# A change to a kernel

A Trainium2 kernel in raw Bass. Each change is traced through the code before it is run; then its result is given, and at the end why.

## The inputs

The reference program's inputs, by name, type and shape:

~~~text
x: float32 [32, 128, 128]
cond_256: float32 [32, 32]
cond_64: float32 [32, 64]
L0_cond_input_basis: float32 [32, 128]
L0_cond_mode_to_rank: float32 [32, 64]
L0_cond_output_basis: float32 [64, 128]
L0_attn_W_q: float32 [128, 128]
L0_attn_W_k: float32 [128, 128]
L0_attn_W_v: float32 [128, 128]
L0_attn_W_o: float32 [128, 128]
L0_attn_gn_weight: float32 [128]
L0_attn_gn_bias: float32 [128]
L0_cond2_rms_w: float32 [128]
L0_cond2_wg_W: float32 [128, 8]
L0_cond2_wg_b: float32 [8]
L0_cond2_gg_W: float32 [32, 8]
L0_cond2_gg_b: float32 [8]
L0_cond2_W1: float32 [8, 128, 256]
L0_cond2_b1: float32 [8, 256]
L0_cond2_W2: float32 [8, 256, 256]
L0_cond2_b2: float32 [8, 256]
L0_cond2_W3: float32 [8, 256, 128]
L0_cond2_b3: float32 [8, 128]
L0_ffn_w_gate: float32 [8, 128]
L0_ffn_W1: float32 [8, 128, 512]
L0_ffn_b1: float32 [8, 512]
L0_ffn_W2: float32 [8, 512, 128]
L0_ffn_b2: float32 [8, 128]
L1_cond_Wqkv: float32 [384, 128]
L1_cond_bqkv: float32 [384]
L1_cond_Wout: float32 [128, 128]
L1_cond_bout: float32 [128]
L1_cond_Wc1: float32 [128, 160]
L1_cond_bc1: float32 [128]
L1_cond_Wc2: float32 [16, 128]
L1_cond_bc2: float32 [16]
L1_cond_We1: float32 [128, 32]
L1_cond_be1: float32 [128]
L1_cond_We2: float32 [128, 128]
L1_cond_be2: float32 [128]
L1_cond_ln_g: float32 [128]
L1_cond_ln_b: float32 [128]
L1_attn_Wq: float32 [128, 1024]
L1_attn_Wk: float32 [128, 1024]
L1_attn_Wv: float32 [128, 1024]
L1_attn_Wb: float32 [128, 8]
L1_attn_Wa: float32 [128, 8]
L1_attn_A_log: float32 [8]
L1_attn_dt_bias: float32 [8]
L1_attn_Wg: float32 [128, 1024]
L1_attn_o_norm_w: float32 [128]
L1_attn_Wo: float32 [1024, 128]
L1_attn_W_fc: float32 [128, 512]
L1_attn_W_proj: float32 [512, 128]
L1_cond2_q_right: float32 [4, 32]
L1_cond2_spectral_gate: float32 [1, 1, 1, 32]
L1_ffn_W_in: float32 [128, 512]
L1_ffn_b_in: float32 [512]
L1_ffn_W_out: float32 [512, 128]
L1_ffn_b_out: float32 [128]
~~~

## The kernel

This version passes the check below. Parts that the changes do not touch are left out, as marked.

~~~python
from contextlib import ExitStack
import concourse.bass as bass
import numpy as np
from concourse import mybir
B = 32
T = 128
D = 128
GB = 4
GROUPS = B // GB
GT = GB * T
NE = 8
HALVES = 2
# ... lines 13 to 24 left out
    def turn(self, it, per_turn, before=0):
# ... lines 26 to 30 left out
class Memory:
# ... lines 32 to 37 left out
    def sb(self, name, shape, dt=F32):
        return self.ctx.enter_context(self.nc.sbuf_tensor(f"{self.stage}_{name}", shape, dt))
    def ps(self, name, shape, dt=F32):
        return self.ctx.enter_context(self.nc.psum_tensor(f"{self.stage}_{name}", shape, dt))
    def sem(self, name):
        self.sems.append(self.nc.alloc_semaphore(f"{self.stage}_{name}"))
# ... lines 44 to 173 left out
def mixing_basis(nc, w, c, dram, start_loads):
    K, R = 32, 64
    with ExitStack() as ctx:
# ... lines 177 to 200 left out
        with nc.Block() as block:
            @block.sync
            def _(sp):
# ... lines 204 to 208 left out
            def _(pool):
                nc.gpsimd.memset(c["none"][:], 0.0).then_inc(emptied, 1)
            @block.scalar
            def _(act):
# ... lines 213 to 218 left out
            def _(pe):
# ... lines 220 to 232 left out
            def _(dve):
# ... lines 234 to 240 left out
                ch.link(nc.vector.scalar_tensor_tensor(a[0:R, :], w["ident"][0:R, 0:R], 1e-4, gram_ps[:], ALU.mult, ALU.add))
# ... lines 242 to 248 left out
                def eliminate(turn):
                    col = [bass.ds(turn * 2 + j, 1) for j in range(2)]
                    nc.vector.tensor_tensor(diag[:], w["ident"][0:R, 0:R].unsqueeze(1).to_broadcast([R, 2, R]),
# ... lines 252 to 269 left out
                nc.vector.tensor_tensor(diag[:, 0, :], w["ident"][0:R, 0:R], cols[0:R, :], ALU.mult).then_inc(picked, 1)
# ... lines 271 to 279 left out
def retention(nc, w, c, dram, landed):
# ... lines 281 to 283 left out
    with ExitStack() as ctx:
# ... lines 285 to 326 left out
        with nc.Block() as block:
            @block.sync
            def _(sp):
# ... lines 330 to 333 left out
            def _(pool):
# ... lines 335 to 366 left out
            def _(pe):
# ... lines 368 to 422 left out
                def turns(n):
                    pe.wait_ge(x1_kept, n + 1)
                    for b in range(GB):
                        last = nc.tensor.transpose(tb[:, b * T:(b + 1) * T], xT[:, n, b * T:(b + 1) * T], w["ident"][:])
# ... lines 427 to 483 left out
            def _(act):
# ... lines 485 to 541 left out
            def _(dve):
# ... lines 543 to 679 left out
def tiles_first(nc, m, w, c, dram, E2, loaded_2):
    HT, XR, WR, AR, YS = 2, 4, 5, 6, 3
# ... lines 682 to 714 left out
    def tensor(pe):
        def turn(t):
# ... lines 717 to 719 left out
            for j in range(2):
                last = nc.tensor.transpose(xT_ps[t % 2][:, j * 128:(j + 1) * 128], xg[:, t % XR, j, 0:D], w["ident"][:])
# ... lines 722 to 811 left out
def field_basis(nc, m, w, c, dram, banks):
# ... lines 813 to 834 left out
    def tensor(pe):
# ... lines 836 to 841 left out
        nc.tensor.transpose(fpT_ps[:], fp[:], w["ident"][0:B, 0:B]).then_inc(turned, 1)
# ... lines 843 to 886 left out
def combine_first(nc, m, w, c, dram, loaded_2, banks, stored, YS):
# ... lines 888 to 908 left out
    def tensor(pe):
        def turn(u):
# ... lines 911 to 913 left out
            for b in range(GB):
                last = nc.tensor.transpose(turn_ps[u % 2][:, b * T:(b + 1) * T], g["pairs"][:, u % PR, b, 0, 0:D], w["ident"][:])
# ... lines 916 to 977 left out
def experts_first(nc, w, c, dram, E2, loaded_2):
    with ExitStack() as ctx:
# ... lines 980 to 982 left out
        with nc.Block() as block:
            @block.sync
            def _(sp):
# ... lines 986 to 988 left out
            def _(pe):
# ... lines 990 to 992 left out
            def _(act):
# ... lines 994 to 996 left out
            def _(dve):
# ... lines 998 to 1000 left out
            def _(pool):
                tile_gpsimd(pool)
                mix_gpsimd(pool)
def tiles_second(nc, m, w, c, dram):
    HT, XR, WR, AR, YS = 4, 4, 4, 6, 3
# ... lines 1006 to 1020 left out
    turned, x_kept, staged, h_made, h_kept, y_made, y_kept = (
        m.sem(s) for s in ("turned", "x_kept", "staged", "h_made", "h_kept", "y_made", "y_kept"))
# ... lines 1023 to 1033 left out
    def tensor(pe):
        def turn(t):
# ... lines 1036 to 1038 left out
            for j in range(2):
                last = nc.tensor.transpose(xT_ps[t % 2][:, j * 128:(j + 1) * 128], xg[:, t % XR, j, 0:D], w["ident"][:])
            last.then_inc(turned, 1)
        def first_layer(t):
            pe.wait_ge(x_kept, t + 1)
            pe.wait_ge(staged, t + 1)
            for i in range(HT):
                if t >= 2:
                    pe.wait_ge(h_kept, HT * (t - 2) + i // 2 * 2 + 2)
                nc.tensor.matmul(hidden(t, i), F1(t, i), xT[:, t % 2, :], start=True, stop=True).then_inc(h_made, 1)
        def second_layer(t):
            if t >= 2:
                pe.wait_ge(y_kept, t - 1)
            for j in range(2):
                for k in range(HT):
                    if j == 0:
                        pe.wait_ge(h_kept, HT * t + k + 1)
# ... lines 1056 to 1065 left out
    def scalar(act):
        for t in range(TILES):
            if t >= 2:
                act.wait_ge(y_made, t - 1)
            for i in range(HT):
                act.wait_ge(h_made, HT * t + i // 2 * 2 + 2)
                nc.scalar.activation(h[:, t % 2, i, :], hidden(t, i), ACT.Gelu, bias=b1(t, i)).then_inc(h_kept, 1)
# ... lines 1073 to 1107 left out
def combine_second(nc, m, w, c, dram, turn_ps, stored, YS):
# ... lines 1109 to 1131 left out
    def tensor(pe):
        for u in range(GROUPS):
# ... lines 1134 to 1136 left out
            for b in range(GB):
                last = nc.tensor.transpose(turn_ps[u % 2][:, b * T:(b + 1) * T], rows[:, u % 2, b, :], w["ident"][:])
# ... lines 1139 to 1157 left out
def experts_second(nc, w, c, dram):
    with ExitStack() as ctx:
# ... lines 1160 to 1162 left out
        with nc.Block() as block:
            @block.sync
            def _(sp):
# ... lines 1166 to 1168 left out
            def _(pe):
# ... lines 1170 to 1172 left out
            def _(act):
                tile_scalar(act)
            @block.vector
            def _(dve):
# ... lines 1177 to 1179 left out
            def _(pool):
                tile_gpsimd(pool)
def field_attention(nc, w, c, dram):
# ... lines 1183 to 1185 left out
    with ExitStack() as ctx:
# ... lines 1187 to 1230 left out
        names = ("primed q_made q_kept k_made k_kept km_made v_made v_kept vm_made c1_kept t_made t_kept z_made z_kept z_exp coh_kept "
                 "s_made peak exps rz_made fe_made f_made f_kept turned pt_kept y_made y_kept o_made a_kept sq_kept ms_made "
                 "ba_kept r_made dg_made rt_made h_kept scaled z_sized ba_exp one_kept ln_kept g_kept al_exp al_turned al_out "
# ... lines 1234 to 1239 left out
        with nc.Block() as block:
            @block.sync
            def _(sp):
                def store_before(u, slot):
                    sp.wait_ge(s["a_kept"], u + 1)
                    sp.dma_start(dram["aT"][slot, :, :].squeeze(0), aT[:]).then_inc(s["a_stored"], 16)
                    sp.wait_ge(s["h_kept"], u + 1 + H0)
# ... lines 1247 to 1275 left out
            def _(pool):
# ... lines 1277 to 1307 left out
                def root(u):
# ... lines 1309 to 1311 left out
                    nc.gpsimd.tensor_tensor(dg[:], w["ident"][:].unsqueeze(1).to_broadcast([128, GB, T]),
# ... lines 1313 to 1339 left out
            def _(pe):
# ... lines 1341 to 1370 left out
                def turn(n, slot, i):
                    pe.wait_ge(s["exps"], n * HQ + i + 1 + EXPS0)
                    pe.wait_ge(s["pt_kept"], n * HQ + i - 1 + TURNED0)
                    for k in range(HQ):
                        last = nc.tensor.transpose(pt_ps[i % 2][:, k, :], p[:, slot, i * HQ + k, :], w["ident"][:])
# ... lines 1376 to 1384 left out
                def turn_factors(u, h):
                    pe.wait_ge(s["fe_made"], u * GB + 1 + FE0)
                    for b in range(GB):
                        last = nc.tensor.transpose(xa[:, b * T:(b + 1) * T], fe[:, h, b, :, :].rearrange("p h d -> p (h d)"), w["ident"][:])
# ... lines 1389 to 1403 left out
                def alpha_turn():
                    pe.wait_ge(s["al_exp"], 1)
                    for g in range(GROUPS):
                        bank = y_ps if g < GROUPS // 2 else xa
                        at = g % (GROUPS // 2) * T
                        last = nc.tensor.transpose(bank[0:GB * GH, at:at + T], al[:, g, :, :].rearrange("p b h -> p (b h)"), w["ident"][:])
# ... lines 1410 to 1417 left out
                with pe.Fori(0, TURNS) as it:
                    for half in range(2):
                        u = it * 2 + half
                        for b in range(GB):
# ... lines 1422 to 1425 left out
                            if b == 0:
                                pe.wait_ge(s["v_kept"], u + 1)
                                pe.wait_ge(s["h_kept"], u + H0)
# ... lines 1429 to 1467 left out
                pe.wait_ge(s["h_kept"], GROUPS + H0)
# ... lines 1469 to 1474 left out
                pe.wait_ge(s["h_kept"], GROUPS + 1 + H0)
                alpha_turn()
            @block.scalar
            def _(act):
# ... lines 1479 to 1544 left out
            def _(dve):
# ... lines 1546 to 1590 left out
                def norm(u):
                    dve.wait_ge(s["rt_made"], u + 1)
                    dve.wait_ge(s["h_stored"], u * 16 + 16)
                    nc.vector.tensor_tensor(hT[:], xa[:], aT[:], ALU.mult).then_inc(s["h_kept"], 1)
# ... lines 1595 to 1624 left out
                dve.sem_inc(s["h_kept"], H0)
# ... lines 1626 to 1673 left out
def delta_rule(nc, w, dram, x3, late, start_late, late_in):
    H, HH = 8, 4
# ... lines 1676 to 1679 left out
    HT, Q = 4, 32
# ... lines 1681 to 1687 left out
    with ExitStack() as ctx:
# ... lines 1689 to 1696 left out
        kq = x3[:].rearrange("p g t -> p (g t)").rearrange("p (a h t) -> p a h t", a=2, h=H)
# ... lines 1698 to 1728 left out
        x_ps = [m.ps(f"xp{i}", [128, HH, 2 * T]) for i in range(2)]
        z_ps = [m.ps(f"zp{i}", [128, HH, T]) for i in range(2)]
        n_ps = m.ps("np", [128, GT])
        w_ps = m.ps("wp", [128, HH, T])
# ... lines 1733 to 1759 left out
        heads = [slice(i * HH, (i + 1) * HH) for i in range(2)]
# ... lines 1761 to 1768 left out
        with nc.Block() as block:
            @block.sync
            def _(sp):
# ... lines 1772 to 1890 left out
            def _(pe):
# ... lines 1892 to 1896 left out
                def project_kq(p, units):
                    for u in units:
# ... lines 1899 to 1903 left out
                        ps = x_ps[h // HH][:, h % HH, :]
# ... lines 1905 to 1927 left out
                def key_products(p, i):
                    for j, h in enumerate(range(i * HH, (i + 1) * HH)):
                        last = nc.tensor.matmul(x_ps[i][:, j, :], kq[:, p.half, h, 0:T], kq[:, p.half, h, :], start=True, stop=True)
                    last.then_inc(s["kkq_made"], 1)
                def invert(r, i):
                    for j, h in enumerate(range(i * HH, (i + 1) * HH)):
# ... lines 1934 to 1939 left out
                def project_v(r, i):
# ... lines 1941 to 1943 left out
                    nc.tensor.matmul(z_ps[i][:].rearrange("p h t -> p (h t)"), hv[:, r.half, :], w["dWv"][:, i * GT:(i + 1) * GT],
                                     start=True, stop=True).then_inc(s["v_made"], 1)
                def solve(r, wave):
# ... lines 1947 to 1956 left out
                    for j in range(2):
                        for pair, g in pieces(wave):
                            h = 2 * pair + j
                            last = nc.tensor.matmul(z_ps[h // HH][g * BL:(g + 1) * BL, h % HH, :], ct[:, h, g * BL:(g + 1) * BL], sv[:, h, :],
                                                    start=True, stop=True)
                    last.then_inc(s["z_made"], 1)
                def attend(r, i):
                    pe.wait_ge(s["z_kept"], r.n * SOLVED[-1] + (SOLVED[-1] if i else SOLVED[WAVES - PAIRS // 2 - 1] + 1))
                    pe.wait_ge(s["ad_kept"], r.n * 2 + i + 1)
                    for j, h in enumerate(range(i * HH, (i + 1) * HH)):
                        last = nc.tensor.matmul(z_ps[i][:, j, :], ad[:, h, :], sv[:, h, :], start=True, stop=True)
                    last.then_inc(s["o_made"], 1)
                def turn_output(r, i, after_residual):
# ... lines 1970 to 1974 left out
                    for j, h in enumerate(range(i * HH, (i + 1) * HH)):
                        last = nc.tensor.transpose(w_ps[:, j, :], og[:, h, :], w["ident"][:])
                    last.then_inc(s["ot_made"], 1)
                def output(r, some):
                    if some.start == 0:
                        pe.wait_ge(s["ot_kept"], r.n * 2 + 4)
                    for h in some:
                        last = nc.tensor.matmul(w_ps[:, 0, :], w["dWo"][:, h, :], oT[:, h, :], start=(h == 0), stop=(h == H - 1))
# ... lines 1983 to 1998 left out
                    else:
                        pe.wait_ge(s["f2_made"], g * HT)
                    for j in range(HT):
                        last = nc.tensor.matmul(fc_ps[HT - 1], w["Wproj"][:, j, :], f2[:, j, :], start=(j == 0), stop=(j == HT - 1))
                    last.then_inc(s["y_made"], 1)
                def turn_quaternions():
                    pe.wait_ge(s["sides_made"], 1)
                    pe.wait_ge(s["mm_read"], 3)
                    nc.tensor.matmul(n_ps[:, 0:D], side[:, 0, :], side[:, 1, :], start=True, stop=True).then_inc(s["rot_made"], 1)
                def turn_weights():
                    pe.wait_ge(s["win_made"], 1)
                    pe.wait_ge(s["mm_read"], 5)
                    for j in range(HT):
                        last = nc.tensor.transpose(n_ps[:, j * D:(j + 1) * D], w["WinT"][:, j, :], w["ident"][:])
                    last.then_inc(s["win_turned"], 1)
                def step(t, k):
                    r, q, p, before, g = Row(t, k), Row(t, k + AHEAD), Row(t, k + AHEAD + 1), Row(t, k - 1), group_of(t, k)
                    if r.b % 2 == 0:
                        pe.wait_ge(inv_in[r.b // 2][r.pair], (t + 1) * 16 * NB)
                    for i in range(2):
                        if looped(t) or k == 0:
                            pe.wait_ge(s["sq_kept"], r.n + AHEAD + 1)
                        else:
                            pe.wait_ge(s["ad_kept"], (r.n - 1) * 2 + i + 1)
                            if g is not None and g > 0:
                                pe.wait_ge(s["y_kept" if i else "rl_kept"], g if i else g * HT)
                        invert(r, i)
                    if looped(t):
                        norm_columns(q)
                    for i in range(2):
                        project_v(r, i)
                    if looped(t):
                        for i in range(2):
                            pe.wait_ge(s["ad_kept"], r.n * 2 + i + 1)
                            key_products(q, i)
                    for i in range(2):
                        project_gate(r, i)
                    for wave in range(WAVES):
                        solve(r, wave)
                        if looped(t) and wave < len(FILL) - 1:
                            project_kq(p, range(FILL[wave], FILL[wave + 1]))
                        if g is not None and wave in FED:
                            feed(r, g, FED.index(wave))
                        if wave == 1:
                            turn_output(before, 0, not looped(t) and k > 0)
                        if wave == 3:
                            turn_output(before, 1, False)
                        if wave == 4:
                            output(before, range(0, 2))
                    if g is not None:
                        if g == 3:
                            pe.wait_ge(s["rot_kept"], 1)
                        if g == 5:
                            pe.wait_ge(s["win_kept"], 1)
                        if g > 0:
                            pe.wait_ge(s["mm_read"], g)
                        mean_square(g)
                    for i in range(2):
                        attend(r, i)
                    output(before, range(2, H))
                    if g is not None:
                        project_back(g)
                    if g == 2:
                        turn_quaternions()
                    if g == 4:
                        turn_weights()
                    if looped(t):
                        norms(p)
                project_ahead(Row(0, 0))
                for k in range(AHEAD + 1):
                    p = Row(0, k)
                    norms(p, k > 0)
                    if k < AHEAD:
                        project_ahead(Row(0, k + 1))
                        norm_columns(p)
                        for i in range(2):
                            if k:
                                pe.wait_ge(s["la_kept"], 2 * k + i - 1)
                            key_products(p, i)
                pe.wait_ge(s["la_kept"], 2 * AHEAD)
# ... lines 2079 to 2084 stand in the diff
                    turn_output(last, i, i == 0)
                output(last, range(H))
            @block.scalar
            def _(act):
                def square(p):
                    nc.scalar.activation(sq[:], kq[:, p.half, :, :], ACT.Square).then_inc(s["sq_kept"], 1)
                def keep_ahead(p):
                    for i in range(4):
                        act.wait_ge(s["pre_made"], p.n * 4 + i + 1)
                        nc.scalar.activation(kq[:, p.half, 2 * i:2 * i + 2, :].rearrange("p h t -> p (h t)"),
                                             z_ps[i % 2][:].rearrange("p h t -> p (h t)"), ACT.Silu).then_inc(s["pre_kept"], 1)
                    act.wait_ge(s["pre_kept"], p.n * 4 + 4)
                    square(p)
                def keep_kq(p, i):
                    act.wait_ge(s["kq_made"], (p.n - AHEAD - 1) * 2 + i + 1)
                    nc.scalar.activation(kq[:, p.half, heads[i], :], x_ps[i][:], ACT.Silu).then_inc(s["kq_kept"], 1)
                def keep_v(r):
                    for i in range(2):
                        act.wait_ge(s["v_made"], r.n * 2 + i + 1)
                        nc.scalar.activation(sv[:, heads[i], :], z_ps[i][:], ACT.Silu).then_inc(s["v_kept"], 1)
                def turn_kept(r, i):
                    act.wait_ge(s["ot_made"], r.n * 2 + i + 3)
                    nc.scalar.copy(oT[:, heads[i], :], w_ps[:]).then_inc(s["ot_kept"], 1)
                def scale_output(t, k):
                    r = Row(t, k)
                    if by_power(t, k):
                        act.wait_ge(s["turn_root"], k - 1)
                    else:
                        act.wait_ge(s["rs_made"], r.n + 2)
                    for i in range(2):
                        act.wait_ge(s["og_kept"], r.n * 2 + i + 3)
                        for h in range(i * HH, (i + 1) * HH):
                            last = nc.scalar.activation(og[:, h, :], og[:, h, :], ACT.Identity, scale=rt[:, H + h:H + h + 1])
                        last.then_inc(s["o_done"], 1)
                def scale_v(r):
                    act.wait_ge(s["v_kept"], r.n * 2 + 2)
                    for h in range(HH, H):
                        last = nc.scalar.activation(sv[:, h, :], sv[:, h, :], ACT.Identity, scale=kn[:, r.slot, h:h + 1])
                    last.then_inc(s["high_made"], 1)
                def square_group(g):
                    act.wait_ge(s["mlp_in"], g * 32 + 32)
                    nc.scalar.activation(slot(g)[2], slot(g)[0], ACT.Square).then_inc(s["msq_kept"], 1)
                def keep_fed(g, j):
                    if g == 0 and j == 0:
                        act.wait_ge(s["la_kept"], 2 * B)
                        act.wait_ge(al_in[0], 16 * (B // 2 + 1))
                    elif g > 1 and j == 0:
                        act.wait_ge(s["f2_made"], (g - 1) * HT)
                    act.wait_ge(s["fc_made"], g * HT + j + 1)
                    if g == 1:
                        act.wait_ge(s["f2_first"], j + 1)
                    nc.scalar.activation(rl[:, j, :], fc_ps[j], ACT.Relu).then_inc(s["rl_kept"], 1)
                    if g == 0:
                        act.wait_ge(s["rl_kept"], j + 1)
                        nc.scalar.activation(f2[:, j, :], rl[:, j, :], ACT.Square).then_inc(s["f2_first"], 1)
                def square_output(r, i):
                    act.wait_ge(s["o_made"], r.n * 2 + i + 1)
                    for j in range(HH):
                        last = nc.scalar.activation(ad[:, i * HH + j, :], z_ps[i][:, j, :], ACT.Square, scale=T ** -0.5,
                                                    accum_out=ms[:, i * HH + j:i * HH + j + 1])
                    last.then_inc(s["osq_kept"], 1)
                def step(t, k):
                    r, p, before, g = Row(t, k), Row(t, k + AHEAD + 1), Row(t, k - 1), group_of(t, k)
                    scale_output(t, k - 1)
                    for i in range(2):
                        act.wait_ge(s["c_kept"], r.n * 2 + i + 1)
                        nc.scalar.copy(ad[:, heads[i], :], x_ps[i][:, :, T:]).then_inc(s["ad_kept"], 1)
                    keep_v(r)
                    for i in range(2):
                        act.wait_ge(s["g_made"], r.n * 2 + i + 1)
                        nc.scalar.activation(gw[:, heads[i], :], z_ps[i][:], ACT.Silu).then_inc(s["g_kept"], 1)
                    scale_v(r)
                    if g is not None:
                        square_group(g)
                        keep_fed(g, 0)
                    turn_kept(before, 0)
                    if looped(t):
                        keep_kq(p, 0)
                    if g is not None:
                        keep_fed(g, 1)
# ... lines 2165 to 2190 left out
            def _(pool):
# ... lines 2192 to 2251 left out
            def _(dve):
# ... lines 2253 to 2267 left out
                def keep_la(p, i):
# ... lines 2269 to 2271 left out
                    for j, h in enumerate(range(i * HH, (i + 1) * HH)):
# ... lines 2273 to 2275 left out
                def scale_v(r):
                    dve.wait_ge(s["v_kept"], r.n * 2 + 1)
                    nc.vector.tensor_tensor(sv[:, heads[0], :], sv[:, heads[0], :], kn[:, r.slot, heads[0]].unsqueeze(2).to_broadcast([128, HH, T]),
                                            ALU.mult).then_inc(s["low_made"], 1)
                def solve(r, wave):
# ... lines 2281 to 2283 left out
                    for pair, g in pieces(wave):
                        rows, two, at = slice(g * BL, (g + 1) * BL), slice(2 * pair, 2 * pair + 2), slice(2 * pair % HH, 2 * pair % HH + 2)
                        nc.vector.tensor_tensor(sv[rows, two, :], sv[rows, two, :], z_ps[2 * pair // HH][rows, at, :], ALU.subtract).then_inc(s["z_kept"], 1)
                def residual(r):
# ... lines 2288 to 2290 left out
                    nc.vector.tensor_tensor(xo[:, r.half, :], aT[:, r.half, :], w_ps[:, 0, :], ALU.add).then_inc(s["x_kept"], 1)
# ... lines 2292 to 2296 left out
                def keep_group(g):
                    dve.wait_ge(s["r2_made"], g + 1)
                    dve.wait_ge(s["y_made"], g + 1)
                    nc.vector.tensor_tensor(x3[:, g, :], fc_ps[HT - 1], slot(g)[3], ALU.mult).then_inc(s["y_kept"], 1)
                    dve.wait_ge(s["y_kept"], g + 1)
                    dve.wait_ge(s["xs_made"], g + 1)
                    nc.vector.tensor_tensor(x3[:, g, :], x3[:, g, :], slot(g)[1], ALU.add).then_inc(s["y_scaled"], 1)
# ... lines 2304 to 2321 left out
                def keep_rotation():
                    dve.wait_ge(s["rot_made"], 1)
                    nc.vector.tensor_copy(w["rotT"][:], n_ps[:, 0:D]).then_inc(s["rot_kept"], 1)
# ... lines 2325 to 2337 left out
                def keep_input_weights():
                    dve.wait_ge(s["win_turned"], 1)
                    nc.vector.tensor_copy(w["win"][:].rearrange("p j h -> p (j h)"), n_ps[:]).then_inc(s["win_kept"], 1)
# ... lines 2341 to 2360 left out
                def step(t, k):
# ... lines 2362 to 2364 left out
                    for i in range(2):
                        dve.wait_ge(s["ca_made"], r.n * 2 + i + 1)
                        nc.vector.tensor_tensor(ct[:, heads[i], :], x_ps[i][:, :, 0:T],
                                                w["offblock"][:].unsqueeze(1).to_broadcast([128, HH, T]), ALU.mult).then_inc(s["c_kept"], 1)
# ... lines 2369 to 2400 left out
                ch.link(nc.vector.tensor_copy(eye[:], w["ident"][:].unsqueeze(1).to_broadcast([128, H, T])))
# ... lines 2402 to 2416 left out
def last_layer(nc, w, dram, x3):
    HT = 4
# ... lines 2419 to 2421 left out
    with ExitStack() as ctx:
# ... lines 2423 to 2429 left out
        xr = m.sb("xr", [128, GROUPS, GT])
        hid = m.sb("hid", [128, GROUPS, HT, GT])
        out = m.sb("out", [128, 2, GT])
        gsc = m.sb("gsc", [128, HT])
        am = m.sb("am", [128, GROUPS + 1])
        table = m.sb("table", [128, 1])
        peak = m.sb("peak", [128, 1])
        one = m.sb("one", [1, 1])
        sc = m.sb("sc", [128, 2])
        isc = m.sb("isc", [128, 1])
        shift = m.sb("shift", [128, 1])
        f_ps = [m.ps(f"fp{j}", [128, GT]) for j in range(HT)]
        ms_ps, y_ps, r_ps, s_ps = (m.ps(n, [128, GT]) for n in ("msp", "yp", "rp", "sp"))
        h_ps = [f_ps, [ms_ps, y_ps, r_ps, s_ps]]
        turn_ps = [r_ps, s_ps]
        o_ps = [y_ps, r_ps]
        out_stored = [m.sem(f"out_stored{i}") for i in range(2)]
        names = ("x_in xs_in sq_kept fc_made rl_kept f2_low f2_high ms_made r2_read r2_made xs_made y_made y_scaled x3_made xr_made xr_kept am_made "
                 "peak_made peak_turned one_made one_spread shifted scaled h_scaled xi_rounded xi_made x3b_made h_made h_kept t_low_made t_high_made "
                 "t_low t_high o_made o_kept chain").split()
        s = {n: m.sem(n) for n in names}
        pieces = lambda g: 2 if g == 0 else 1
        before = lambda g: sum(pieces(i) for i in range(g))
        def parts(g, first):
            return [slice(first + i * 2 // pieces(g), first + (i + 1) * 2 // pieces(g)) for i in range(pieces(g))]
        with nc.Block() as block:
            @block.sync
            def _(sp):
                sp.dma_start(xp[:], dram["xpT"][GROUPS, :, :]).then_inc(s["x_in"], 16)
                sp.dma_start(xs[:], dram["x2T"][GROUPS, :, :]).then_inc(s["xs_in"], 16)
                for g in range(GROUPS):
                    sp.wait_ge(s["o_kept"], g + 1)
                    sp.dma_start(dram["outT"][g, :, :], out[:, g % 2, :]).then_inc(out_stored[g % 2], 16)
                for half in range(2):
                    sp.wait_ge(out_stored[half], 16 * GROUPS // 2)
            @block.tensor
            def _(pe):
                def turn_x3(g):
                    if g == LAST_ONE:
                        pe.wait_ge(s["x3_made"], 1)
                    if g > 1:
                        pe.wait_ge(s["xr_kept"], g - 1)
                    nc.tensor.matmul(turn_ps[g % 2][:], w["rotT"][:], x3[:, g, :], start=True, stop=True).then_inc(s["xr_made"], 1)
                def spread(k):
                    pe.wait_ge(s["peak_made"], k + 1)
                    nc.tensor.matmul(s_ps[0:1, 0:128], peak[:], w["ident"][:], start=True, stop=True).then_inc(s["peak_turned"], 1)
                    pe.wait_ge(s["one_made"], k + 1)
                    nc.tensor.matmul(s_ps[:, 128:129], w["ones"][0:1, :], one[:], start=True, stop=True).then_inc(s["one_spread"], 1)
                def hidden(g):
                    pe.wait_ge(s["xi_made"], g + 1)
                    for j in range(HT):
                        if g > 1:
                            pe.wait_ge(s["h_kept"], (g - 2) * HT + j + 1)
                        nc.tensor.matmul(h_ps[g % 2][j][:], w["win"][:, j, :], xr[:, g, :], start=True, stop=True).then_inc(s["h_made"], 1)
                def output(g):
                    if g > 1:
                        pe.wait_ge(s["o_kept"], g - 1)
                    for i in range(pieces(g)):
                        for high in range(2):
                            pe.wait_ge(s["t_high" if high else "t_low"], before(g) + i + 1)
                            for j in range(*parts(g, 2 * high)[i].indices(HT)):
                                first, final = i == 0 and high == 0 and j == 0, j == HT - 1
                                last = nc.tensor.matmul(o_ps[g % 2][:], w["Wout2"][:, j, :], f2[:, g % 3, j, :], start=first, stop=final)
                    last.then_inc(s["o_made"], 1)
                def feed(j):
                    nc.tensor.matmul(f_ps[j][:], w["Wfc"][:, j * D:(j + 1) * D], xp[:], start=True, stop=True).then_inc(s["fc_made"], 1)
                for g in range(3):
                    turn_x3(g)
                pe.wait_ge(s["x_in"], 16)
                feed(0)
                pe.wait_ge(s["sq_kept"], 1)
                nc.tensor.matmul(ms_ps[:], w["mean"][:], sq[:], start=True, stop=True).then_inc(s["ms_made"], 1)
                for j in range(1, HT):
                    feed(j)
                for j in range(HT):
                    if j < HT - 1:
                        pe.wait_ge(s["f2_low"], j + 1)
                    else:
                        pe.wait_ge(s["f2_high"], 1)
                    last = nc.tensor.matmul(y_ps[:], w["Wproj"][:, j, :], f2[:, 0, j, :], start=(j == 0), stop=(j == HT - 1))
# ... lines 2510 to 2519 stand in the diff
            def _(act):
                def keep_xr(g):
                    act.wait_ge(s["xr_made"], g + 1)
                    nc.scalar.copy(xr[:, g, :], turn_ps[g % 2][:]).then_inc(s["xr_kept"], 1)
                def keep_hidden(g):
                    for j in range(HT):
                        act.wait_ge(s["h_made"], g * HT + j + 1)
                        nc.scalar.activation(hid[:, g, j, :], h_ps[g % 2][j][:], ACT.Gelu, bias=w["bin"][:, j:j + 1], scale=gsc[:, j:j + 1]).then_inc(s["h_kept"], 1)
                def round_low(g):
                    for i, part in enumerate(parts(g, 0)):
                        act.wait_ge(s["t_low_made"], before(g) + i + 1)
                        nc.scalar.activation(f2[:, g % 3, part, :], f2[:, g % 3, part, :], ACT.Identity, bias=shift[:]).then_inc(s["t_low"], 1)
                keep_xr(0)
                keep_xr(1)
                act.wait_ge(s["x_in"], 16)
                nc.scalar.activation(sq[:], xp[:], ACT.Square).then_inc(s["sq_kept"], 1)
                for j in range(HT):
                    act.wait_ge(s["fc_made"], j + 1)
                    nc.scalar.activation(rl[:, j, :], f_ps[j][:], ACT.Relu).then_inc(s["rl_kept"], 1)
                    if j == 0:
                        keep_xr(2)
                act.wait_ge(s["rl_kept"], HT)
                nc.scalar.activation(f2[:, 0, HT - 1, :], rl[:, HT - 1, :], ACT.Square).then_inc(s["f2_high"], 1)
                for g in range(3, GROUPS):
                    keep_xr(g)
                nc.scalar.activation(table[:], w["bin"][:, 0:1], ACT.Gelu)
                act.wait_ge(s["shifted"], 1)
                act.wait_ge(s["scaled"], 1)
                for g in range(GROUPS):
                    keep_hidden(g)
                for g in range(GROUPS):
                    round_low(g)
            @block.gpsimd
            def _(pool):
                def round_high(g):
                    for i, part in enumerate(parts(g, 2)):
                        pool.wait_ge(s["t_high_made"], before(g) + i + 1)
                        nc.gpsimd.tensor_tensor(f2[:, g % 3, part, :], f2[:, g % 3, part, :],
                                                shift[:].unsqueeze(2).to_broadcast([128, part.stop - part.start, GT]), ALU.add).then_inc(s["t_high"], 1)
                for j in range(HT - 1):
                    pool.wait_ge(s["rl_kept"], j + 1)
                    nc.gpsimd.tensor_tensor(f2[:, 0, j, :], rl[:, j, :], rl[:, j, :], ALU.mult).then_inc(s["f2_low"], 1)
                pool.wait_ge(s["x_in"], 16)
                pool.wait_ge(s["xs_in"], 16)
                nc.gpsimd.tensor_tensor(xs[:], xs[:], xp[:], ALU.add).then_inc(s["xs_made"], 1)
                pool.wait_ge(s["shifted"], 1)
                for g in range(GROUPS):
                    pool.wait_ge(s["xi_rounded"], g + 1)
                    nc.gpsimd.tensor_tensor(xr[:, g, :], xr[:, g, :], shift[:].to_broadcast([128, GT]), ALU.add).then_inc(s["xi_made"], 1)
                for g in range(GROUPS):
                    nc.gpsimd.tensor_tensor(x3[:, g, :], x3[:, g, :], w["bout2"][:].to_broadcast([128, GT]), ALU.add).then_inc(s["x3b_made"], 1)
                for g in range(GROUPS):
                    round_high(g)
            @block.vector
            def _(dve):
                ch = Chain(dve, s["chain"])
                def peak_of_xr(g):
                    dve.wait_ge(s["xr_kept"], g + 1)
                    nc.vector.tensor_reduce(am[:, g:g + 1], xr[:, g, :], AX.X, ALU.max, apply_absolute_value=True).then_inc(s["am_made"], 1)
                def scale(k):
                    dve.wait_ge(s["am_made"], GROUPS * (k + 1) + k)
                    ch.link(nc.vector.tensor_reduce(peak[:], am[:, 0:GROUPS + k], AX.X, ALU.max))
                    nc.vector.tensor_scalar(peak[:], peak[:], TINY, None, ALU.max).then_inc(s["peak_made"], 1)
                    dve.wait_ge(s["peak_turned"], k + 1)
                    nc.vector.tensor_reduce(one[:], s_ps[0:1, 0:128], AX.X, ALU.max).then_inc(s["one_made"], 1)
                    dve.wait_ge(s["one_spread"], k + 1)
                    ch.link(nc.vector.reciprocal(sc[:, k:k + 1], s_ps[:, 128:129]))
                    ch.link(nc.vector.tensor_scalar(sc[:, k:k + 1], sc[:, k:k + 1], A16, None, ALU.mult))
                def round_xr(g):
                    nc.vector.tensor_scalar(xr[:, g, :], xr[:, g, :], sc[:, 0:1], ROUND, ALU.mult, ALU.add).then_inc(s["xi_rounded"], 1)
                def hidden_peak(g):
                    some = 2 if g == LAST_ONE else 1
                    for i in range(some):
                        part = slice(i * HT // some, (i + 1) * HT // some)
                        dve.wait_ge(s["h_kept"], g * HT + part.stop)
                        nc.vector.tensor_reduce(am[:, g + i:g + i + 1], hid[:, g, part, :].rearrange("p j t -> p (j t)"), AX.X, ALU.max,
                                                apply_absolute_value=True).then_inc(s["am_made"], 1)
                def round_hidden(g):
                    if g > 2:
                        dve.wait_ge(s["o_made"], g - 2)
# ... lines 2600 to 2604 left out
                def output(g):
# ... lines 2606 to 2608 left out
                    nc.vector.scalar_tensor_tensor(out[:, g % 2, :], o_ps[g % 2][:], isc[:], x3[:, g, :], ALU.mult, ALU.add).then_inc(s["o_kept"], 1)
# ... lines 2610 to 2620 left out
                nc.vector.tensor_tensor(x3[:, LAST_ONE, :], y_ps[:], r2[:], ALU.mult).then_inc(s["y_scaled"], 1)
                dve.wait_ge(s["y_scaled"], 1)
                dve.wait_ge(s["xs_made"], 1)
                nc.vector.tensor_tensor(x3[:, LAST_ONE, :], x3[:, LAST_ONE, :], xs[:], ALU.add).then_inc(s["x3_made"], 1)
# ... lines 2625 to 2643 left out
SHARED = {"ident": (128, 128), "ones": (128, 128), "mean": (128, 128)}
# ... lines 2645 to 2659 left out
DELTA = {"dWq": (128, 1024), "dWk": (128, 1024), "dWv": (128, 1024), "dWg": (128, 1024), "dWo": (128, 8, 128),
# ... lines 2661 to 2664 left out
TURNED = {"win": (128, 4, 128), "rotT": (128, 128), "in_scale": (128, 4)}
BASIS = ("raw", "OBT", "WqkvT", "ones", "wg1", "rms_w", "wgb", "ggb", "condT", "ggW", "ident")
KEPT = {"wg1": (128, 8), "obw": (64, 384), "gball": (128, GB + B, 8), "mtr": (32, 64), "c1b": (128, 2 * GB + B), "expA": (128, 8), "bqs": (128, 1)}
INPUTS = {"xT": (GROUPS + 2, 128, GT), **SHARED, **HEADS, **MIXING, **EXPERTS, **EXPERTS_2, **FIELDS, **DELTA, **LAST}
def program(nc, I, outT):
# ... lines 2670 to 2691 left out
    def arrived(k, started=True):
        with nc.Block() as block:
            @block.sync
            def _(sp):
# ... lines 2696 to 2698 left out
    with ExitStack() as layer1:
# ... lines 2700 to 2722 left out
        x3 = layer1.enter_context(nc.sbuf_tensor("w_x3", (128, GROUPS, GT), F32))
# ... lines 2724 to 2731 left out
        delta_rule(nc, w, dram, x3, late, lambda sp: start(sp, "last"), loaded["last"])
        last_layer(nc, w, dram, x3)
def laid_out(i):
# ... lines 2735 to 2745 left out
    a["ident"], a["ones"], a["mean"] = eye, np.ones((128, 128), f), np.full((128, 128), 1 / D, f)
# ... lines 2747 to 2810 left out
    I = {k: nc.dram_tensor(f"in_{k}_dram", shape, F32, kind="ExternalInput").ap() for k, shape in INPUTS.items()}
# ... lines 2812 to 2815 left out
~~~

## The check

Each version is built for the chip and then run in the instruction-level simulator with its race detector on. The run must end, and the outputs must be finite and agree with the reference within bounds. A version can fail by a data race, a semaphore race, a deadlock, NaN or inf, wrong values, a read of memory that it has not written, or a refusal by the build. The simulator fills memory that was never written with NaN and refuses most reads of bytes that still belong to an earlier tile.

## Change 1, to the kernel above

~~~diff
--- before.py
+++ after.py
@@ -2079,6 +2079,8 @@
                 pe.wait_ge(s["pre_kept"], 4 * AHEAD + 4)
                 pe.wait_ge(s["primed"], 1)
                 pe.wait_ge(s["folded"], 1)
+                for _ in range(6):
+                    nc.tensor.matmul(w_ps[:].rearrange("p h t -> p (h t)"), w["ident"][:], w["dWv"][:, 0:HH * T], start=True, stop=True)
                 turns(pe, step)
                 last = Row(ROW_TURNS - 1, RING - 1)
                 for i in range(2):
@@ -2510,10 +2512,18 @@
                 last.then_inc(s["y_made"], 1)
                 for g in range(3, GROUPS):
                     turn_x3(g)
+                def stay_at_work(n):
+                    for _ in range(n):
+                        nc.tensor.matmul(f_ps[HT - 1][:], w["rotT"][:], w["win"][:].rearrange("p j d -> p (j d)"), start=True, stop=True)
+                stay_at_work(2)
                 spread(0)
+                stay_at_work(2)
                 for g in range(GROUPS):
                     hidden(g)
+                pe.wait_ge(s["h_kept"], (GROUPS - 1) * HT)
+                stay_at_work(4)
                 spread(1)
+                stay_at_work(2)
                 for g in range(GROUPS):
                     output(g)
             @block.scalar
~~~

### Trace

1. The diff, hunk by hunk.
   - Hunk 1 (`delta_rule`, tensor queue, after the waits on `pre_kept`, `primed`, `folded`): six matmuls into `w_ps` from `w["ident"]` and `w["dWv"][:, 0:HH * T]`, with no increment.
   - Hunk 2 (`last_layer`, tensor queue): `stay_at_work(n)` writes `f_ps[3]` from `w["rotT"]` and `w["win"]`. It is called with 2 before `spread(0)`, 2 after it, 4 before `spread(1)` and 2 after it. One wait is added: `h_kept >= (GROUPS - 1) * HT`.

2. Shapes in hunk 1. `w_ps` is [128, 4, 128] fp32, 512 columns, 2048 bytes, one bank. `HH * T` = 512 and `dWv` is (128, 1024), so columns 0 to 511 exist. The stationary operand is 128 by 128 from SBUF. The output stays within 512 fp32 columns. Legal.

3. Who wrote `dWv` before this read? `project_v` reads the same tensor, `w["dWv"][:, i * GT:(i + 1) * GT]`, early in the first step. Its leading wait lines are left out, as is the wait for the delta weights. The added matmuls stand after the waits on `primed` and `folded`, so if the folding touches this weight it is ordered. The start of the DMA is not printed; no printed line places that wait between the new matmuls and `project_v`. This remains a small residue.

4. Can another engine be reading or writing `w_ps` at that moment? Its printed users are `turn_output`, `output`, `turn_kept` (ACT) and `residual` (DVE). `turn_kept(before, 0)` in the first step has r.n = -1 and waits `ot_made >= 1`, which only `turn_output` raises, later on the same tensor queue. `residual` reads `w_ps[:, 0, :]`; its waits are left out, but what it needs is the result of `output`, also later. The visible prologue uses `z_ps` (`keep_ahead`) and `x_ps` (`key_products`). The bodies of `norms` and `norm_columns` are left out, so a prologue reader of `w_ps` cannot be wholly excluded; the printed lines show none.

5. Do leftovers spoil values? The six matmuls all have `start=True`. `turn_output` then transposes four blocks over the whole bank, and `output` opens with `start=(h == 0)`. The Trainium skill's PSUM page says a matmul with `first_mm` overwrites its output. MATMULs start and complete in program order, so the new writes precede the transposes. Since no increment was added, `ot_made` keeps its counts. Closed.

6. Hunk 2, first call. `f_ps[3]` was written by `feed(3)` and is read by ACT: `nc.scalar.activation(rl[:, j, :], f_ps[j][:], ACT.Relu)`, j = 3. Is that read over? The tensor queue waited `f2_high >= 1` before the last `Wproj` matmul. ACT raises `f2_high` only after `act.wait_ge(s["rl_kept"], HT)`, that is 4, which includes the read of `f_ps[3]`. No later reader exists until `hidden(0)`. The wait on `f2_high` closes it.

7. Operands. `win` is (128, 4, 128), flattened to 512 columns; `rotT` is (128, 128). `win` was written in `keep_input_weights`, and the tensor queue waited `win_kept >= 1` at g == 5. `rotT` was covered by `rot_kept >= 1` at g == 3, and `turn_x3` already reads it. Neither is written again in printed `last_layer` lines. The output is one full bank. Legal and initialized.

8. Second call, between `spread(0)` and `hidden(0)`. `spread` uses `s_ps`; `f_ps[3]` is idle. `hidden(0)` j = 3 overwrites it with `start=True` before its `h_made` increment, in program order, so ACT sees the true product.

9. Third call. `f_ps[3]` is `h_ps[0][3]`, used by groups 0, 2, 4, 6. GROUPS = 8, so the wait is for 28. Trips: group 0 j = 3 gives `h_kept` 4; group 4 gives 20; group 6 gives 6*4+4 = 28. The final read of that bank is exactly the 28th increment. Group 7 sits in `h_ps[1]`: `ms_ps`, `y_ps`, `r_ps`, `s_ps`, different banks, so ACT may still read there. Off by one? No: 28 covers j = 3 itself.

10. Can the new wait hang? `hidden(7)` j = 3 last waited for (7-2)*4+4 = 24. ACT needs `h_made` up to 28, raised by `hidden(6)`, already issued. ACT's `keep_hidden` needs nothing from after `spread(1)`. `h_kept` has only ACT increments. No cycle and no semaphore race.

11. Fourth call. After `spread(1)` the outputs use `o_ps = [y_ps, r_ps]`; nobody reads `f_ps[3]` again. `spread(1)` keeps its own waits, and `o_made` counts are unchanged.

12. Weighing. No printed fault is met. The riskiest new access is the third call's write to `f_ps[3]`, closed by `pe.wait_ge(s["h_kept"], (GROUPS - 1) * HT)`. The residue is the unprinted prologue use of `w_ps`. The forecast is that the version passes.

Verdict before the run: it passes the check (chance of passing: 90 in 100).

### Result

The version passed the check.

## Why change 1 passed

A near version failed with a data race:

~~~text
RaceCondition: Single-core race (core 0)
WRITE(w_x3) without proper synchronization with prior op READ(w_x3) which is PE instruction #6531, but this WRITE is only synchronized with PE instructions through #6529.
Prior Instruction I-19730 :  PE Matmult out=[dt.float32@last_fp3_set:[[512, 128], [1, 512]]] in=[dt.float32@w_x3_set:[[4096, 128], [1, 512]], dt.float32@w_rotT_set:[[128, 128], [1, 128]]] start_tensor_calc=True stop_tensor_calc=True tile_size=(128, 128) tile_position=(0, 0) 
[cut]
~~~

From that version to this one:

~~~diff
--- before.py
+++ after.py
@@ -2515,5 +2515,5 @@
                 def stay_at_work(n):
                     for _ in range(n):
-                        nc.tensor.matmul(f_ps[HT - 1][:], w["rotT"][:], x3[:, 0, :], start=True, stop=True)
+                        nc.tensor.matmul(f_ps[HT - 1][:], w["rotT"][:], w["win"][:].rearrange("p j d -> p (j d)"), start=True, stop=True)
                 stay_at_work(2)
                 spread(0)
~~~

The riskiest choice is what `stay_at_work` reads, because its matmuls carry no increment, so no semaphore directly marks when they finish. They now read `w["rotT"]` and `w["win"]`. The printed writers are `keep_rotation` and `keep_input_weights`. The tensor queue waited for them with `pe.wait_ge(s["rot_kept"], 1)` and `pe.wait_ge(s["win_kept"], 1)`, and no printed line of `last_layer` rewrites either.

The near version read `x3[:, 0, :]`. After `shifted` and eight `xi_rounded` waits, Pool runs `nc.gpsimd.tensor_tensor(x3[:, g, :], x3[:, g, :], w["bout2"]...)`. The lines that raise `shifted` and call `round_xr` are left out; by the printed `scale`, which waits for `one_spread`, that chain appears to reach back on the tensor queue only as far as the last matmul of `spread(0)`. The message fits: the write is ordered through #6529, the read is #6531, likely the second matmul of the `stay_at_work(2)` that follows. The writing instruction is cut from the message, so Pool's add is likely, not named. The deciding rule comes from the message: an engine's write must be synchronized with another engine's prior read of those bytes.

The output side also holds. `f_ps[HT - 1]` is `h_ps[0][3]`, last read for group 6, and `pe.wait_ge(s["h_kept"], (GROUPS - 1) * HT)` is 28, exactly that read. Before `spread(0)`, `f2_high` covers the Relu read. Removing either wait was not run.

On a chip. No chip run of this version is shown, and a pass in the simulator leaves that open.

The trace in hindsight. The forecast was right. Step 7 decided it on the input side: the two operands have earlier writers, both waited for, and no printed later one. Steps 6 and 9 decided it for the output bank; recounted, `h_kept` is 4 after group 0, 20 after group 4 and 28 after group 6, and `hidden(7)` last waits for 24. Steps 3 and 4 rested on left-out lines: where the wait for the `dWv` load stands, and whether `norms` or `norm_columns` touches `w_ps`. The pass settles both doubts for the check. The trace did not ask who writes the operands late in `last_layer` beyond one sentence, yet that is where the near version failed.

To carry over. When filler matmuls without an increment are added to a queue, check every later writer of their operands on other engines, not only who wrote them first. Then check that the last reader of their output bank is waited for by count.
